# A change to a kernel

A Trainium2 kernel in Tile for eight cores. Each change is traced through the code before it is run; then its result is given, and at the end why.

## The inputs

From the reference program:

~~~python
kernel_name = 'mk_macaron_d1_jaxref_r4_87b581'
_drawn_inputs = setup_float32
def setup_float32(seed: int=0):
    np.random.seed(seed)
    _w = jnp.asarray
    def _L0_attn_setup():
        import jax, jax.numpy as jnp
        import numpy as np
        EPS = 1e-15
        HEAD_DIM = 32
        PAD_VAL = 1.0
        key = jax.random.key(0)
        k1, k2, k3, k4 = jax.random.split(key, 4)
        B, N, C = (2, 1024, 512)
        s = 1.0 / np.sqrt(C).astype(np.float32)
        x = jax.random.normal(k1, (B, N, C), jnp.float32)
        w_qkv = jax.random.normal(k2, (3 * C, C), jnp.float32) * s
        w_proj = jax.random.normal(k3, (C, C), jnp.float32) * s
        b_proj = jax.random.normal(k4, (C,), jnp.float32) * 0.01
        return {'x': x, 'w_qkv': w_qkv, 'w_proj': w_proj, 'b_proj': b_proj}
    _L0_attn_in = _L0_attn_setup()
    def _L0_ffn_setup():
        import jax, jax.numpy as jnp
        import numpy as np
        GROUP_SIZE = 64
        def ternary_quant(w_fp32, g=GROUP_SIZE):
            w = w_fp32.astype(jnp.bfloat16)
            w_g = w.reshape(-1, g)
            scale = jnp.clip(jnp.mean(jnp.abs(w_g), axis=-1, keepdims=True), 1e-08, None)
            q = jnp.clip(jnp.round(w_g / scale), -1, 1)
            w_hat = (q * scale).reshape(w.shape)
            return w + jax.lax.stop_gradient(w_hat - w)
        def rms_norm(x):
            eps = jnp.finfo(x.dtype).eps.astype(jnp.float32)
            xf = x.astype(jnp.float32)
            inv = jax.lax.rsqrt(jnp.mean(xf * xf, axis=-1, keepdims=True) + eps)
            return (xf * inv).astype(x.dtype)
        key = jax.random.key(0)
        k1, k2, k3 = jax.random.split(key, 3)
        B, S, D = (2, 512, 512)
        H = 4 * D
        x = jax.random.normal(k1, (B, S, D), dtype=jnp.float32).astype(jnp.bfloat16)
        w_gate_up = jax.random.normal(k2, (2 * H, D), dtype=jnp.float32) * 0.02
        w_proj = jax.random.normal(k3, (D, H), dtype=jnp.float32) * 0.02
        return {'x': x, 'w_gate_up': w_gate_up, 'w_proj': w_proj}
    _L0_ffn_in = _L0_ffn_setup()
    _d = {'L0_attn_x': _L0_attn_in['x'], 'L0_attn_w_qkv': _L0_attn_in['w_qkv'], 'L0_attn_w_proj': _L0_attn_in['w_proj'], 'L0_attn_b_proj': _L0_attn_in['b_proj'], 'L0_ffn_w_gate_up': _L0_ffn_in['w_gate_up'], 'L0_ffn_w_proj': _L0_ffn_in['w_proj']}
    _x0 = _d['L0_attn_x']
    _d['L0_attn_x'] = jax.random.normal(jax.random.fold_in(jax.random.key(0), 1), (4, 512, 512), dtype=_x0.dtype)
    del _x0
    return _d
def setup_float32(seed=0):
    import zlib
    import numpy as np
    out = dict(_drawn_inputs(seed))
    spreads = {}
    factors = {'L0_attn_b_proj': 6.522}
    for name, (base, spread) in spreads.items():
        noise = np.random.default_rng([zlib.crc32(name.encode()), seed]).standard_normal(out[name].shape)
        drawn = base * np.exp(spread * noise) if base else spread * noise
        out[name] = jnp.asarray(drawn.astype(out[name].dtype))
    for name, factor in factors.items():
        out[name] = (out[name] * factor).astype(out[name].dtype)
    return out
def setup_inputs():
    return {k: jnp.asarray(v).astype(jnp.bfloat16) for k, v in setup_float32(0).items()}
~~~

## The kernel

This version passes the check below.

~~~python
import numpy as np
import ml_dtypes
from concourse import bass, mybir
from concourse.libnrt import (
    PhysicalAddress,
    get_dma_mask_from_physical,
    logical_to_physical_core_id,
)
BF = mybir.dt.bfloat16
F32 = mybir.dt.float32
ACT = mybir.ActivationFunctionType
ALU = mybir.AluOpType
ENG = mybir.EngineType
TAIL = [(0, 256), (256, 128), (384, 128)]
PIECES = [(0, 1), (1, 2), (2, 4)]
LN_EPS = 1e-5
RMS_EPS = 1.1920928955078125e-07
DEN_EPS = 1e-15
def input_shard_spec():
    return {
        "L0_attn_x": ("core_a", ("core_b", "hbm"), None),
        "L0_ffn_w_gate_up": (("core_a", "core_b", "hbm"), None),
        "L0_ffn_w_proj": (None, ("core_a", "core_b", "hbm")),
        "L0_attn_w_proj": (("core_a", "core_b", "hbm"), None),
    }
def _consts():
    p = np.arange(128)
    ident = np.eye(128, dtype=np.float32)
    blk64 = (p[:, None] // 64 == p[None, :] // 64) / 128.0
    maskh = (p[:, None] // 32 == p[None, :] // 32) * 1.0
    mask4 = (p[:, None] // 32 == np.arange(4)[None, :]) * 1.0
    return np.concatenate([ident, blk64, maskh, mask4], axis=1).astype(ml_dtypes.bfloat16)
def _node_core(arm, rank):
    lg = arm.logical - arm.logical % 8 + rank
    return logical_to_physical_core_id(lg, arm.node_id_4, trn_type="TRN2")
def kernel(tc, ins, outs):
    nc = tc.nc
    x = ins["L0_attn_x"][:, :, :].flatten_outer_dims()
    wgu = ins["L0_ffn_w_gate_up"]
    wpf = ins["L0_ffn_w_proj"]
    wqkv = ins["L0_attn_w_qkv"]
    wpa = ins["L0_attn_w_proj"]
    bpa = ins["L0_attn_b_proj"]
    out = outs[0][:, :, :].flatten_outer_dims()
    consts_d = nc.inline_tensor(_consts(), name="consts_tab")
    PE, VE, SE, PO, SP = nc.tensor, nc.vector, nc.scalar, nc.gpsimd, nc.sync
    sb = tc.tile_pool(name="sb", bufs=1)
    wk = tc.tile_pool(name="wk", bufs=2)
    ps = tc.psum_pool(name="ps", bufs=1)
    with sb as sb, wk as wk, ps as ps, tc.manual_schedule():
        wraw = [sb.tile([128, 512], BF, name=f"wraw{i}") for i in range(4)]
        consts = sb.tile([128, 388], BF, name="consts")
        x0 = [sb.tile([128, 512], BF, name=f"x0_{t}") for t in range(2)]
        wpraw = sb.tile([128, 4, 256], BF, name="wpraw")
        awraw = [sb.tile([128, 512], BF, name=f"awraw{j}") for j in range(2)]
        bias_b = sb.tile([128, 512], BF, name="bias_b")
        SP.dma_start(out=wraw[0][:], in_=wgu[0:128, :])
        SE.dma_start(out=consts[:], in_=consts_d[:, :])
        SP.dma_start(out=x0[0][:], in_=x[0:128, :])
        SE.dma_start(out=x0[1][:], in_=x[128:256, :])
        for i in range(1, 4):
            SP.dma_start(out=wraw[i][:], in_=wgu[128 * i : 128 * (i + 1), :])
        SP.dma_start(out=wpraw[:], in_=wpf.rearrange("(t p) h -> p t h", p=128))
        pid = SP.partition_id()
        SP.dma_start(out=awraw[0][:], in_=wqkv[bass.ds(pid * 128, 128), :])
        SP.dma_start(out=awraw[1][0:64, :], in_=wqkv[bass.ds(pid * 64 + 1024, 64), :])
        SP.dma_start(out=awraw[1][64:128, :], in_=wpa[:, :])
        SP.dma_start(out=bias_b[:], in_=bpa[:].unsqueeze(0).to_broadcast([128, 512]))
        ident = consts[:, 0:128]
        blk64 = consts[:, 128:256]
        maskh = consts[:, 256:384]
        mask4 = consts[:, 384:388]
        gu_g = [sb.tile([128, 8, 4, 128], BF, name=f"gug{c}") for c in range(1, 4)]
        gu_m = [sb.tile([128, 4, 128], BF, name=f"gum{c}") for c in range(1, 4)]
        g0_g = [sb.tile([128, 8, b - a, 128], BF, name=f"g0g{h}") for h, (a, b) in enumerate(PIECES)]
        g0_m = [sb.tile([128, b - a, 128], BF, name=f"g0m{h}") for h, (a, b) in enumerate(PIECES)]
        wp_g = [sb.tile([128, 8, 512], BF, name=f"wpg{u}") for u in range(2)]
        wp_m = [sb.tile([128, 512], BF, name=f"wpm{u}") for u in range(2)]
        aw_g = sb.tile([128, 8, 2, 4, 128], BF, name="awg")
        aw_m = sb.tile([128, 2, 4, 128], BF, name="awm")
        kv_m = [sb.tile([128, 4, 33], BF, name=f"kvm{t}") for t in range(2)]
        kv_p = [sb.tile([128, 3, 4, 33], BF, name=f"kvp{t}") for t in range(2)]
        o_g = [sb.tile([128, 8, 512], BF, name="og0")] + [sb.tile([128, 8, 256], BF, name=f"og1{h}") for h in range(2)]
        warm = sb.tile([128, 512], BF, name="warm")
        ones1 = sb.tile([128, 1], BF, name="ones1")
        mhalf = sb.tile([128, 2], F32, name="mhalf")
        dum = sb.tile([128, 1], F32, name="dum")
        vaug = [[sb.tile([128, 8, 33], BF, name=f"vaug{t}{h}") for h in range(2)] for t in range(2)]
        PO.memset(warm[:], 0.0)
        VE.memset(ones1[:], 1.0)
        VE.memset(mhalf[:], -0.5)
        VE.memset(dum[:], 0.0)
        eps16 = sb.tile([128, 16], F32, name="eps16")
        VE.memset(eps16[:], DEN_EPS)
        for t in range(2):
            for h in range(2):
                PO.memset(vaug[t][h][:, :, 32:33], 1.0)
        SE.activation(dum[:], dum[:], ACT.Silu)
        def mm_bank():
            return ps.tile([128, 512], F32, name="mm", tag="mm", bufs=4)
        def tp_bank():
            return ps.tile([128, 4, 128], BF, name="tp", tag="tp", bufs=2)
        def warm_up(n):
            wb = ps.tile([128, 512], F32, name="big", tag="big", bufs=1)
            for _ in range(n):
                PE.matmul(wb[:], lhsT=warm[:, 0:128], rhs=warm[:], start=True, stop=True)
        shared = [t[:] for t in gu_g + g0_g + wp_g + [aw_g] + kv_p + o_g]
        with tc.collective(replica_groups=[list(range(8))], shared_outs=shared, sems=15) as cc:
            sems = list(cc.sems)
            def gather(dst, src, k):
                inc = cc.remote_dma_broadcast_einops(dst, src, remote_sem=sems[k], repeat="R p f -> S p R f")
                cc.wait_inc(sems[k], inc, acquire=[dst])
            def q_abs(tp, n):
                ab = wk.tile([128, 512], BF, name="q_ab", tag="q_ab", bufs=4)
                SE.activation(ab[:, :n], tp, ACT.Abs, scale=2.0)
                return ab
            def q_sgn(tp, n):
                sg = wk.tile([128, 512], BF, name="q_sg", tag="q_sg", bufs=4)
                SE.activation(sg[:, :n], tp, ACT.Sign)
                return sg
            def q_mean(ab, n):
                S = ps.tile([128, 512], F32, name="big", tag="big", bufs=1)
                PE.matmul(S[:, :n], lhsT=blk64, rhs=ab[:, :n], start=True, stop=True)
                return S
            def q_steps(dst, S, ab, sg, n, pool=False):
                sc = wk.tile([128, 512], BF, name="q_sc", tag="q_sc", bufs=2)
                u = wk.tile([128, 512], BF, name="q_u", tag="q_u", bufs=2)
                v = wk.tile([128, 512], BF, name="q_v", tag="q_v", bufs=2)
                VE.tensor_scalar(sc[:, :n], S[:, :n], 1e-8, None, ALU.max)
                (PO if pool else VE).tensor_tensor(v[:, :n], sg[:, :n], sc[:, :n], ALU.mult)
                if pool:
                    yield
                VE.tensor_tensor(u[:, :n], ab[:, :n], sc[:, :n], ALU.is_gt)
                if pool:
                    yield
                VE.tensor_tensor(dst, u[:, :n], v[:, :n], ALU.mult)
                yield
            def q_fin(*a):
                for _ in q_steps(*a):
                    pass
            def flat(ap):
                return ap.rearrange("p k n -> p (k n)")
            def gu_T(c):
                tp = tp_bank()
                for k in range(4):
                    PE.transpose(tp[:, k], wraw[c][:, 128 * k : 128 * (k + 1)], ident)
                return flat(tp[:])
            def wp_T(u):
                tp = tp_bank()
                for t in range(4):
                    PE.transpose(tp[:, t], wpraw[:, t, 128 * u : 128 * (u + 1)], ident)
                return flat(tp[:])
            def ln_stats(srcs):
                st = wk.tile([128, 2, 6], F32, name="ln_st", tag="ln_st", bufs=4)
                for i, s in enumerate(srcs):
                    VE.bn_stats(st[:, i, :], s)
                return st
            def ln_aggr(st, n):
                mv = wk.tile([128, 2], F32, name="ln_mv", tag="ln_mv", bufs=4)
                VE.bn_aggr(mv[:], st[:, 0:n, :])
                return mv
            def ln_rstd(mv):
                rs = wk.tile([128, 1], F32, name="ln_rs", tag="ln_rs", bufs=4)
                ve = wk.tile([128, 1], F32, name="ln_ve", tag="ln_ve", bufs=4)
                VE.tensor_scalar(ve[:], mv[:, 1:2], LN_EPS, None, ALU.add)
                PO.tensor_tensor(rs[:], ve[:], mhalf[:, 0:1], ALU.pow)
                return rs, ve
            def transpose4(src):
                tp = tp_bank()
                for k in range(4):
                    PE.transpose(tp[:, k], src[:, 128 * k : 128 * (k + 1)], ident)
                return tp
            def gu_w(j, R, k):
                if j == 0:
                    h = min(k, 2)
                    return g0_g[h][:, R, k - h, :], g0_g[h][:, R + 4, k - h, :]
                return gu_g[j - 1][:, R, k, :], gu_g[j - 1][:, R + 4, k, :]
            def wp_w(i):
                j, R = i // 4, i % 4
                return wp_g[j % 2][:, 2 * R + j // 2, :]
            def unit_mm(bank, i, xnT, ks, tok=slice(0, 256), half_w=256, off=0):
                for h in range(2):
                    for k in ks:
                        PE.matmul(
                            bank[:, 256 * h + off : 256 * h + off + half_w],
                            lhsT=gu_w(i // 4, i % 4, k)[h],
                            rhs=xnT[:, k, tok],
                            start=(k == 0 and (h == 0 or len(ks) == 4)),
                            stop=(k == 3),
                            skip_group_check=True,
                        )
            def unit_post(bank, hT_dst, sq_eng=PO):
                sl = wk.tile([128, 256], BF, name="f_sl", tag="f_sl", bufs=3)
                SE.activation(sl[:], bank[:, 0:256], ACT.Silu)
                VE.tensor_tensor(hT_dst, bank[:, 256:512], sl[:], ALU.mult)
                sq = wk.tile([128, 256], BF, name="f_sq", tag="f_sq", bufs=4)
                sq_eng.tensor_tensor(sq[:], hT_dst, hT_dst, ALU.mult)
                return sq
            def rms_inv(ssp, n):
                iv = wk.tile([128, 2], F32, name="f_iv", tag="f_iv", bufs=4)
                inv = wk.tile([128, 2], F32, name="f_inv", tag="f_inv", bufs=4)
                VE.tensor_scalar(iv[:, :n], ssp, 4.0 / 2048.0, 4.0 * RMS_EPS, ALU.mult, ALU.add)
                PO.tensor_tensor(inv[:, :n], iv[:, :n], mhalf[:, :n], ALU.pow)
                return inv
            warm_up(5)
            tps = []
            for h in range(2):
                tp = tp_bank()
                for k in range(2):
                    PE.transpose(tp[:, k], wraw[0][:, 128 * (2 * h + k) : 128 * (2 * h + k + 1)], ident)
                tps.append(flat(tp[:, 0:2, :]))
            abs0 = [q_abs(tps[h], 256) for h in range(2)]
            sg0 = [q_sgn(tps[h], 256) for h in range(2)]
            Sm = [None, None]
            for h in range(2):
                Sm[h] = mm_bank()
                PE.matmul(Sm[h][:, 0:256], lhsT=blk64, rhs=abs0[h][:, 0:256], start=True, stop=True)
            tp1 = gu_T(1)
            a1 = q_abs(tp1, 512), q_sgn(tp1, 512)
            S1 = q_mean(a1[0], 512)
            warm_bank = mm_bank()
            for _ in range(4):
                PE.matmul(warm_bank[:], lhsT=warm[:, 0:128], rhs=warm[:], start=True, stop=True)
            def piece(h, pool=False):
                a, b = PIECES[h]
                cs = slice(128 * (a % 2), 128 * (a % 2) + 128 * (b - a))
                return q_steps(flat(g0_m[h][:]), Sm[a // 2][:, cs], abs0[a // 2][:, cs], sg0[a // 2][:, cs], 128 * (b - a), pool)
            def piece_gather(h):
                gather(g0_g[h][:].rearrange("p R k n -> p R (k n)"), flat(g0_m[h][:]), h)
            st = [ln_stats([x0[t][:]]) for t in range(2)]
            mv = [ln_aggr(st[t], 1) for t in range(2)]
            ve2 = wk.tile([128, 2, 2], F32, name="ve2", tag="ve2", bufs=1)
            for t in range(2):
                VE.tensor_scalar(ve2[:, 0, t : t + 1], mv[t][:, 1:2], LN_EPS, None, ALU.add)
            PO.tensor_tensor(ve2[:, 1, :], ve2[:, 0, :], mhalf[:], ALU.pow)
            for _ in piece(0):
                pass
            piece_gather(0)
            xn = [wk.tile([128, 512], BF, name="ln_xn", tag="ln_xn", bufs=2) for t in range(2)]
            nb = wk.tile([128, 1], F32, name="ln_nb", tag="ln_nb", bufs=1)
            VE.scalar_tensor_tensor(nb[:], mv[1][:, 0:1], -1.0, ve2[:, 1, 1:2], ALU.mult, ALU.mult)
            VE.tensor_scalar(xn[0][:], x0[0][:], mv[0][:, 0:1], ve2[:, 1, 0:1], ALU.subtract, ALU.mult)
            SE.activation(xn[1][:], x0[1][:], ACT.Identity, bias=nb[:], scale=ve2[:, 1, 1:2])
            for _ in piece(1):
                pass
            piece_gather(1)
            xnT1 = sb.tile([128, 4, 256], BF, name="xnT1")
            for t in range(2):
                tpx = transpose4(xn[t])
                SE.activation(xnT1[:, :, 128 * t : 128 * (t + 1)], tpx[:], ACT.Copy)
            p2 = piece(2, True)
            c1 = q_steps(flat(gu_m[0][:]), S1, *a1, 512, True)
            next(p2)
            next(c1)
            next(p2)
            next(p2)
            piece_gather(2)
            next(c1)
            next(c1)
            gather(gu_g[0][:].rearrange("p R k n -> p R (k n)"), flat(gu_m[0][:]), 3)
            def prep_gu(c):
                tp = gu_T(c)
                return q_abs(tp, 512), q_sgn(tp, 512)
            def fin_gu(c, ab, sg):
                S = q_mean(ab, 512)
                q_fin(flat(gu_m[c - 1][:]), S, ab, sg, 512)
                gather(gu_g[c - 1][:].rearrange("p R k n -> p R (k n)"), flat(gu_m[c - 1][:]), c + 2)
            def prep_wp(u):
                tp = wp_T(u)
                return q_abs(tp, 512), q_sgn(tp, 512)
            def fin_wp(u, ab, sg):
                S = q_mean(ab, 512)
                q_fin(wp_m[u][:], S, ab, sg, 512)
                gather(wp_g[u][:], wp_m[u][:], 6 + u)
            def prep_aw():
                for j in range(2):
                    tp = tp_bank()
                    for k in range(4):
                        PE.transpose(tp[:, k], awraw[j][:, 128 * k : 128 * (k + 1)], ident)
                    SE.activation(aw_m[:, j], tp[:], ACT.Copy)
            def fin_aw():
                gather(aw_g[:].rearrange("p R j k n -> p R (j k n)"), aw_m[:].rearrange("p j k n -> p (j k n)"), 8)
            hT1 = sb.tile([128, 16, 256], BF, name="hT1")
            ssp = ps.tile([128, 2], F32, name="ss", tag="ss", bufs=1)
            pend = []
            def ss1(i, sq):
                for t in range(2):
                    PE.matmul(ssp[:, t : t + 1], lhsT=sq[:, 128 * t : 128 * (t + 1)], rhs=ones1[:], start=(i == 0 and t == 0), stop=(i == 15), skip_group_check=True)
            def post1(bank, i):
                pend.append((i, unit_post(bank, hT1[:, i, :], VE if i == 15 else PO)))
                if len(pend) > 3:
                    ss1(*pend.pop(0))
            a2 = prep_gu(2)
            banks = [mm_bank() for _ in range(4)]
            for i in range(4):
                unit_mm(banks[i], i, xnT1, (0,))
            S2 = q_mean(a2[0], 512)
            q_fin(flat(gu_m[1][:]), S2, *a2, 512)
            gather(gu_g[1][:].rearrange("p R k n -> p R (k n)"), flat(gu_m[1][:]), 4)
            for i in range(4):
                unit_mm(banks[i], i, xnT1, (1,))
            a3 = prep_gu(3)
            for i in range(4):
                unit_mm(banks[i], i, xnT1, (2, 3))
                post1(banks[i], i)
            fin_gu(3, *a3)
            w0 = prep_wp(0)
            w1 = []
            nxt = {7: prep_aw, 5: lambda: fin_wp(0, *w0), 6: lambda: w1.extend(prep_wp(1)), 8: lambda: fin_wp(1, *w1), 11: fin_aw}
            for i in range(4, 16):
                b = mm_bank()
                unit_mm(b, i, xnT1, range(4))
                post1(b, i)
                if i in nxt:
                    nxt[i]()
            x1 = [sb.tile([128, 512], BF, name=f"x1_{t}") for t in range(2)]
            x1b = [sb.tile([128, 512], BF, name=f"x1b_{t}") for t in range(2)]
            toks = [slice(128 * t, 128 * (t + 1)) for t in range(2)]
            st0 = wk.tile([128, 2, 6], F32, name="ln_st", tag="ln_st", bufs=4)
            for h in range(2):
                hs = slice(256 * h, 256 * (h + 1))
                op0 = mm_bank()
                for i in range(16):
                    PE.matmul(op0[:, 0:256], lhsT=hT1[:, i, toks[0]], rhs=wp_w(i)[:, hs], start=(i == 0), stop=(i == 15))
                    if h == 0 and i in (4, 8, 13):
                        ss1(*pend.pop(0))
                if h == 0:
                    inv = rms_inv(ssp[:], 2)
                VE.scalar_tensor_tensor(x1[0][:, hs], op0[:, 0:256], inv[:, 0:1], x0[0][:, hs], ALU.mult, ALU.add)
                VE.bn_stats(st0[:, h, :], x1[0][:, hs])
            xc = [wk.tile([128, 512], BF, name="ln_xn", tag="ln_xn", bufs=2) for t in range(2)]
            rst = [None, None]
            ept = [None, None]
            xcT = [sb.tile([128, 4, 128], BF, name=f"xcT{t}") for t in range(2)]
            def attn_ln_eps(t, rs, ve):
                rst[t] = rs
                PO.tensor_tensor(x1b[t][:], x1[t][:], bias_b[:], ALU.add)
                ep = wk.tile([128, 1], F32, name="a_ep", tag="a_ep", bufs=2)
                ept[t] = wk.tile([128, 16], BF, name="a_ept", tag="a_ept", bufs=2)
                PO.tensor_tensor(ep[:], ve[:], rs[:], ALU.mult)
                PO.tensor_scalar(ept[t][:], eps16[:], ep[:], None, ALU.mult)
            def halves_T(src, dst, both):
                tps = [tp_bank(), tp_bank()]
                for h in range(2):
                    for k in range(2):
                        PE.transpose(tps[h][:, k], src[:, 128 * (2 * h + k) : 128 * (2 * h + k + 1)], ident)
                SE.activation(dst[:, 0:2, :], tps[0][:, 0:2], ACT.Copy)
                if both:
                    VE.tensor_copy(dst[:, 2:4, :], tps[1][:, 0:2])
                else:
                    SE.activation(dst[:, 2:4, :], tps[1][:, 0:2], ACT.Copy)
            Ksb = sb.tile([128, 2, 512], BF, name="Ksb")
            qT = sb.tile([128, 2, 4, 128], BF, name="qT")
            kvb = [sb.tile([128, 4, 132], BF, name=f"kvb{t}") for t in range(2)]
            on = [sb.tile([128, 512], BF, name=f"on{t}") for t in range(2)]
            outT = [sb.tile([128, 4, 128], BF, name=f"outT{t}") for t in range(2)]
            x2 = [sb.tile([128, 512], BF, name=f"x2_{t}") for t in range(2)]
            xnT2 = [sb.tile([128, 4, 128], BF, name=f"xnT2_{t}") for t in range(2)]
            kps = {}
            def attn_k(t, ks=(0, 4)):
                if ks[0] == 0:
                    kps[t] = mm_bank()
                kp = kps[t]
                for k in range(*ks):
                    PE.matmul(kp[:], lhsT=xcT[t][:, k, :], rhs=aw_g[:, 4:8, 0, k, :], start=(k == 0), stop=(k == 3))
                if ks[1] == 4:
                    SE.activation(Ksb[:, t, :], kp[:], ACT.Relu, scale=rst[t][:])
            def attn_v(t, h):
                vp = mm_bank()
                for k in range(4):
                    PE.matmul(vp[:, 0:256], lhsT=xcT[t][:, k, :], rhs=aw_g[:, 4 * h : 4 * h + 4, 1, k, 0:64], start=(k == 0), stop=(k == 3))
                vv = vp[:, 0:256].rearrange("p (g e) -> p g e", e=32)
                if h == 0:
                    SE.activation(vaug[t][h][:, :, 0:32], vv, ACT.Copy, scale=rst[t][:])
                    return None
                return lambda: VE.tensor_scalar(vaug[t][h][:, :, 0:32], vv, rst[t][:], None, ALU.mult)
            def attn_kvstate(t):
                kvp = ps.tile([128, 4, 33], F32, name="big", tag="big", bufs=1)
                for g in range(4):
                    for h in range(4):
                        hd = 4 * g + h
                        PE.matmul(kvp[32 * h : 32 * h + 32, g, :], lhsT=Ksb[:, t, 32 * hd : 32 * hd + 32], rhs=vaug[t][hd // 8][:, hd % 8, :], start=True, stop=True, skip_group_check=True, tile_position=(0, 32 * h))
                SE.activation(kv_m[t][:], kvp[:], ACT.Copy)
                for arm in tc.SwitchCoreId([ENG.Pool], n=512):
                    me = arm.logical % 8
                    ph = _node_core(arm, me)
                    tot = 0
                    for d in range(1, 4):
                        q = me - me % 4 + (me + d) % 4
                        pq = _node_core(arm, q)
                        pa = PhysicalAddress.from_phys(pq)
                        m = get_dma_mask_from_physical(ph, pq)
                        cc.remote_dma(kv_p[t][:, d - 1], kv_m[t][:], remote_sem=sems[9 + t], pid=pa.pnc, routing_id=pa.rid, dma_engine_mask=m)
                        tot += bin(get_dma_mask_from_physical(pq, ph)).count("1")
                    cc.wait_inc(sems[9 + t], tot, acquire=[kv_p[t][:]])
            def attn_q(t):
                qp = mm_bank()
                for g in range(4):
                    for k in range(4):
                        PE.matmul(qp[:, 128 * g : 128 * g + 128], lhsT=aw_g[:, g, 0, k, :], rhs=xcT[t][:, k, :], start=(k == 0), stop=(k == 3))
                SE.activation(qT[:, t].rearrange("p g n -> p (g n)"), qp[:], ACT.Relu)
            def attn_state(t):
                s2 = wk.tile([128, 2, 4, 33], BF, name="s2", tag="s2", bufs=2)
                kvc = wk.tile([128, 4, 33], BF, name="kvc", tag="kvc", bufs=2)
                return [
                    lambda: VE.tensor_tensor(s2[:, 0], kv_m[t][:], kv_p[t][:, 0], ALU.add),
                    lambda: VE.tensor_tensor(s2[:, 1], kv_p[t][:, 1], kv_p[t][:, 2], ALU.add),
                    lambda: VE.tensor_tensor(kvc[:], s2[:, 0], s2[:, 1], ALU.add),
                    lambda: VE.tensor_tensor(
                        kvb[t][:, :, 128:132],
                        kvc[:, :, 32:33].to_broadcast([128, 4, 4]),
                        mask4.unsqueeze(1).to_broadcast([128, 4, 4]),
                        ALU.mult,
                    ),
                    lambda: VE.tensor_tensor(
                        kvb[t][:, :, 0:128].rearrange("p g (h e) -> p g h e", h=4),
                        kvc[:, :, 0:32].unsqueeze(2).to_broadcast([128, 4, 4, 32]),
                        maskh.rearrange("p (h e) -> p h e", h=4).unsqueeze(1).to_broadcast([128, 4, 4, 32]),
                        ALU.mult,
                    ),
                ]
            def attn_num(t):
                dnp = ps.tile([128, 16], F32, name="big", tag="big", bufs=1)
                PE.matmul(dnp[:], lhsT=ident, rhs=ept[t][:], start=True, stop=False, skip_group_check=True)
                for g in range(4):
                    PE.matmul(dnp[:, 4 * g : 4 * g + 4], lhsT=qT[:, t, g, :], rhs=kvb[t][:, g, 128:132], start=False, stop=True, skip_group_check=True)
                rc = wk.tile([128, 16], F32, name="a_dn", tag="a_dn", bufs=2)
                VE.reciprocal(rc[:], dnp[:])
                nm = mm_bank()
                for g in range(4):
                    PE.matmul(nm[:, 128 * g : 128 * (g + 1)], lhsT=qT[:, t, g, :], rhs=kvb[t][:, g, 0:128], start=True, stop=True)
                for h in range(2):
                    hs = slice(256 * h, 256 * (h + 1))
                    VE.tensor_tensor(
                        on[t][:, hs].rearrange("p (h e) -> p h e", e=32),
                        nm[:, hs].rearrange("p (h e) -> p h e", e=32),
                        rc[:, 8 * h : 8 * h + 8].unsqueeze(2).to_broadcast([128, 8, 32]),
                        ALU.mult,
                    )
            def out_proj(t, inject):
                pp = mm_bank()
                if inject:
                    PE.matmul(pp[:], lhsT=ident, rhs=x1b[t][:], start=True, stop=False)
                for k in range(4):
                    PE.matmul(pp[:], lhsT=outT[t][:, k, :], rhs=aw_g[:, :, 1, k, 64:128], start=(k == 0 and not inject), stop=(k == 3))
                return pp
            def ln2_stats(t, pp, inject):
                if inject:
                    st = ln_stats([pp[:]])
                    SE.activation(x2[t][:], pp[:], ACT.Copy)
                else:
                    VE.tensor_tensor(x2[t][:], pp[:], x1b[t][:], ALU.add)
                    st = ln_stats([x2[t][:]])
                mv = ln_aggr(st, 1)
                return mv, ln_rstd(mv)[0]
            def ln2_norm(t, mv, rs):
                xn = wk.tile([128, 512], BF, name="ln_xn", tag="ln_xn", bufs=2)
                VE.tensor_scalar(xn[:], x2[t][:], mv[:, 0:1], rs[:], ALU.subtract, ALU.mult)
                return xn
            D1 = [slice(0, 384), slice(384, 512)]
            def down1(bank, h, lo, hi):
                n = D1[h].stop - D1[h].start
                for i in range(lo, hi):
                    PE.matmul(bank[:, 0:n], lhsT=hT1[:, i, toks[1]], rhs=wp_w(i)[:, D1[h]], start=(i == 0), stop=(i == 15))
            st1 = wk.tile([128, 2, 6], F32, name="ln_st", tag="ln_st", bufs=4)
            def x1_half(bank, h):
                hs = D1[h]
                VE.scalar_tensor_tensor(x1[1][:, hs], bank[:, 0 : hs.stop - hs.start], inv[:, 1:2], x0[1][:, hs], ALU.mult, ALU.add)
                return lambda: VE.bn_stats(st1[:, h, :], x1[1][:, hs])
            def center(t, mv):
                VE.tensor_scalar(xc[t][:], x1[t][:], mv[:, 0:1], None, ALU.subtract)
            mv0 = ln_aggr(st0, 2)
            center(0, mv0)
            rs0, ve0 = ln_rstd(mv0)
            attn_ln_eps(0, rs0, ve0)
            b0 = mm_bank()
            down1(b0, 0, 0, 10)
            halves_T(xc[0], xcT[0], True)
            down1(b0, 0, 10, 12)
            attn_k(0)
            attn_v(0, 0)
            attn_v(0, 1)()
            down1(b0, 0, 12, 15)
            attn_kvstate(0)
            down1(b0, 0, 15, 16)
            x1_half(b0, 0)()
            b1 = mm_bank()
            down1(b1, 1, 0, 16)
            sv = attn_state(0)
            sv[0]()
            sv[1]()
            sv[2]()
            bn = x1_half(b1, 1)
            sv[3]()
            bn()
            mv1 = ln_aggr(st1, 2)
            center(1, mv1)
            sv[4]()
            rs1, ve1 = ln_rstd(mv1)
            attn_ln_eps(1, rs1, ve1)
            attn_q(0)
            halves_T(xc[1], xcT[1], False)
            attn_num(0)
            attn_k(1, (0, 3))
            tpo = [tp_bank(), tp_bank()]
            for h in range(2):
                for k in range(2):
                    PE.transpose(tpo[h][:, k], on[0][:, 128 * (2 * h + k) : 128 * (2 * h + k + 1)], ident)
                VE.tensor_copy(outT[0][:, 2 * h : 2 * h + 2, :], tpo[h][:, 0:2])
            attn_k(1, (3, 4))
            attn_v(1, 0)
            st20 = wk.tile([128, 2, 6], F32, name="ln_st", tag="ln_st", bufs=4)
            for h in range(2):
                hs = slice(256 * h, 256 * h + 256)
                pp = mm_bank()
                PE.matmul(pp[:, 0:256], lhsT=ident, rhs=x1b[0][:, hs], start=True, stop=False)
                for k in range(4):
                    PE.matmul(pp[:, 0:256], lhsT=outT[0][:, k, :], rhs=aw_g[:, 4 * h : 4 * h + 4, 1, k, 64:128], start=False, stop=(k == 3))
                VE.bn_stats(st20[:, h, :], pp[:, 0:256])
                SE.activation(x2[0][:, hs], pp[:, 0:256], ACT.Copy)
            mv20 = ln_aggr(st20, 2)
            rs20, _ = ln_rstd(mv20)
            v1b = attn_v(1, 1)
            v1b()
            attn_q(1)
            attn_kvstate(1)
            xn20 = wk.tile([128, 512], BF, name="ln_xn", tag="ln_xn", bufs=2)
            for h in range(2):
                hs = slice(256 * h, 256 * h + 256)
                VE.tensor_scalar(xn20[:, hs], x2[0][:, hs], mv20[:, 0:1], rs20[:], ALU.subtract, ALU.mult)
            halves_T(xn20, xnT2[0], True)
            def send(pieces):
                for arm in tc.SwitchCoreId([ENG.Pool], n=512):
                    me = arm.logical % 8
                    ph = _node_core(arm, me)
                    p0 = _node_core(arm, 0)
                    pa = PhysicalAddress.from_phys(p0)
                    for buf, sem in pieces:
                        if me:
                            cc.remote_dma(buf[:, me], buf[:, 0], remote_sem=sem, pid=pa.pnc, routing_id=pa.rid, dma_engine_mask=get_dma_mask_from_physical(ph, p0))
                        else:
                            tot = sum(bin(get_dma_mask_from_physical(_node_core(arm, q), p0)).count("1") for q in range(1, 8))
                            cc.wait_inc(sem, tot, acquire=[buf[:, 1:8]])
            def store(dst, src):
                with tc.If(pid == 0):
                    for a in range(2):
                        SP.dma_start(out=dst[:, a], in_=src[:, 4 * a : 4 * a + 4, :])
            outv = out.rearrange("(a t b p) f -> t p a b f", a=2, t=2, b=4)
            def gu2(t):
                hT = sb.tile([128, 16, 128], BF, name=f"hT2_{t}")
                ssp = ps.tile([128, 1], F32, name="ss", tag="ss", bufs=1)
                pend = []
                def ss(i, sq):
                    for a in range(2):
                        PE.matmul(ssp[:], lhsT=sq[:, 128 * a : 128 * (a + 1)], rhs=ones1[:], start=(i + a == 0), stop=(i + a == 15), skip_group_check=True)
                for i in range(0, 16, 2):
                    if t == 0:
                        if i == 4:
                            sv = attn_state(1)
                            for f in sv:
                                f()
                        if i == 8:
                            attn_num(1)
                        if i == 12:
                            halves_T(on[1], outT[1], False)
                        if i == 14:
                            pp1 = out_proj(1, False)
                    b = mm_bank()
                    for a in range(2):
                        unit_mm(b, i + a, xnT2[t], range(4), tok=slice(0, 128), half_w=128, off=128 * a)
                    pend.append((i, unit_post(b, hT[:, i : i + 2, :].rearrange("p a n -> p (a n)"), VE if i == 14 else PO)))
                    if len(pend) > 2:
                        ss(*pend.pop(0))
                if t == 0:
                    xn21.append(ln2_stats(1, pp1, False))
                return hT, ssp, pend, ss
            xn21 = []
            hT, ssp, pend, ss = gu2(0)
            op = mm_bank()
            for i in range(16):
                PE.matmul(op[:], lhsT=hT[:, i, :], rhs=wp_w(i), start=(i == 0), stop=(i == 15))
                if i in (5, 9):
                    ss(*pend.pop(0))
                if i == 13:
                    halves_T(ln2_norm(1, *xn21[0]), xnT2[1], True)
            inv = rms_inv(ssp[:], 1)
            VE.scalar_tensor_tensor(o_g[0][:, 0], op[:], inv[:, 0:1], x2[0][:], ALU.mult, ALU.add)
            send([(o_g[0][:], sems[11])])
            store(outv[0], o_g[0][:])
            hT, ssp, pend, ss = gu2(1)
            op = [mm_bank() for _ in TAIL]
            parts = []
            for h, (c, n) in enumerate(TAIL):
                hs = slice(c, c + n)
                for i in range(16):
                    PE.matmul(op[h][:, 0:n], lhsT=hT[:, i, :], rhs=wp_w(i)[:, hs], start=(i == 0), stop=(i == 15))
                    if (h, i) in ((0, 8), (0, 13)):
                        ss(*pend.pop(0))
                if h == 0:
                    inv = rms_inv(ssp[:], 1)
                og = o_g[1 + c // 256]
                part = og[:, :, c % 256 : c % 256 + n]
                VE.scalar_tensor_tensor(part[:, 0], op[h][:, 0:n], inv[:, 0:1], x2[1][:, hs], ALU.mult, ALU.add)
                parts.append((part, sems[12 + h]))
            send(parts)
            for h in range(2):
                store(outv[1][:, :, :, 256 * h : 256 * h + 256], o_g[1 + h][:])
~~~

## The check

Each version is built for the chip and then run in the instruction-level simulator with its race detector on. The run must end, and the outputs must be finite and agree with the reference within bounds. A version can fail by a data race, a semaphore race, a deadlock, NaN or inf, wrong values, a read of memory that it has not written, or a refusal by the build. The simulator fills memory that was never written with NaN and refuses most reads of bytes that still belong to an earlier tile. Tile gives a tile its slot at its first write; tiles of one tag take their slots in the order in which the code first writes them, while other ready work may be reordered; a deadlock over slots is found when the kernel is built. The race detector takes semaphore waits and drains, with what follows from them, as order. Queue order serves between TensorE's matmuls and transposes, except in the row-tile case below; on another engine it does not order a compute instruction's write after an earlier compute instruction's read, whatever the distance. It also counts as data races, when nothing orders them, two engines on one PSUM bank and 32-partition quadrant, reads included; two matmuls from different row tiles of one tiling mode into one bank and quadrant; and two Pool instructions in which different Q7 cores both read or both write the same 16 partitions, the cores being counted from each operand's start partition. A wait on an engine's compute instruction covers its earlier compute instructions. Most reads of SBUF or PSUM bytes last written under another tensor's name are refused, padding included.

## Change 1, to the kernel above

~~~diff
--- before.py
+++ after.py
@@ -1,5 +1,3 @@
-import numpy as np
-import ml_dtypes
 from concourse import bass, mybir
 from concourse.libnrt import (
     PhysicalAddress,
@@ -23,13 +21,6 @@
         "L0_ffn_w_proj": (None, ("core_a", "core_b", "hbm")),
         "L0_attn_w_proj": (("core_a", "core_b", "hbm"), None),
     }
-def _consts():
-    p = np.arange(128)
-    ident = np.eye(128, dtype=np.float32)
-    blk64 = (p[:, None] // 64 == p[None, :] // 64) / 128.0
-    maskh = (p[:, None] // 32 == p[None, :] // 32) * 1.0
-    mask4 = (p[:, None] // 32 == np.arange(4)[None, :]) * 1.0
-    return np.concatenate([ident, blk64, maskh, mask4], axis=1).astype(ml_dtypes.bfloat16)
 def _node_core(arm, rank):
     lg = arm.logical - arm.logical % 8 + rank
     return logical_to_physical_core_id(lg, arm.node_id_4, trn_type="TRN2")
@@ -42,22 +33,19 @@
     wpa = ins["L0_attn_w_proj"]
     bpa = ins["L0_attn_b_proj"]
     out = outs[0][:, :, :].flatten_outer_dims()
-    consts_d = nc.inline_tensor(_consts(), name="consts_tab")
     PE, VE, SE, PO, SP = nc.tensor, nc.vector, nc.scalar, nc.gpsimd, nc.sync
     sb = tc.tile_pool(name="sb", bufs=1)
     wk = tc.tile_pool(name="wk", bufs=2)
     ps = tc.psum_pool(name="ps", bufs=1)
     with sb as sb, wk as wk, ps as ps, tc.manual_schedule():
         wraw = [sb.tile([128, 512], BF, name=f"wraw{i}") for i in range(4)]
-        consts = sb.tile([128, 388], BF, name="consts")
         x0 = [sb.tile([128, 512], BF, name=f"x0_{t}") for t in range(2)]
         wpraw = sb.tile([128, 4, 256], BF, name="wpraw")
         awraw = [sb.tile([128, 512], BF, name=f"awraw{j}") for j in range(2)]
         bias_b = sb.tile([128, 512], BF, name="bias_b")
+        SP.dma_start(out=x0[0][:], in_=x[0:128, :])
         SP.dma_start(out=wraw[0][:], in_=wgu[0:128, :])
-        SE.dma_start(out=consts[:], in_=consts_d[:, :])
-        SP.dma_start(out=x0[0][:], in_=x[0:128, :])
-        SE.dma_start(out=x0[1][:], in_=x[128:256, :])
+        SP.dma_start(out=x0[1][:], in_=x[128:256, :])
         for i in range(1, 4):
             SP.dma_start(out=wraw[i][:], in_=wgu[128 * i : 128 * (i + 1), :])
         SP.dma_start(out=wpraw[:], in_=wpf.rearrange("(t p) h -> p t h", p=128))
@@ -66,10 +54,6 @@
         SP.dma_start(out=awraw[1][0:64, :], in_=wqkv[bass.ds(pid * 64 + 1024, 64), :])
         SP.dma_start(out=awraw[1][64:128, :], in_=wpa[:, :])
         SP.dma_start(out=bias_b[:], in_=bpa[:].unsqueeze(0).to_broadcast([128, 512]))
-        ident = consts[:, 0:128]
-        blk64 = consts[:, 128:256]
-        maskh = consts[:, 256:384]
-        mask4 = consts[:, 384:388]
         gu_g = [sb.tile([128, 8, 4, 128], BF, name=f"gug{c}") for c in range(1, 4)]
         gu_m = [sb.tile([128, 4, 128], BF, name=f"gum{c}") for c in range(1, 4)]
         g0_g = [sb.tile([128, 8, b - a, 128], BF, name=f"g0g{h}") for h, (a, b) in enumerate(PIECES)]
@@ -86,15 +70,28 @@
         mhalf = sb.tile([128, 2], F32, name="mhalf")
         dum = sb.tile([128, 1], F32, name="dum")
         vaug = [[sb.tile([128, 8, 33], BF, name=f"vaug{t}{h}") for h in range(2)] for t in range(2)]
-        PO.memset(warm[:], 0.0)
+        ident_t = sb.tile([128, 128], BF, name="ident")
+        blk64_t = sb.tile([128, 128], BF, name="blk64")
+        maskh_t = sb.tile([128, 128], BF, name="maskh")
+        ident, blk64, maskh = ident_t[:], blk64_t[:], maskh_t[:]
+        mask4 = maskh.rearrange("p (h e) -> p h e", e=32)[:, :, 0]
+        eps16 = sb.tile([128, 16], F32, name="eps16")
+        VE.memset(dum[:], 0.0)
+        VE.memset(warm[:], 0.0)
+        PO.memset(ident, 1.0)
+        PO.affine_select(out=ident, in_=ident, pattern=[[-1, 128]], compare_op=ALU.is_equal, fill=0.0, base=0, channel_multiplier=1)
+        VE.memset(blk64, 0.0)
+        for h in range(2):
+            VE.memset(blk64_t[64 * h : 64 * h + 64, 64 * h : 64 * h + 64], 1.0 / 128.0)
+        VE.memset(mhalf[:], -0.5)
         VE.memset(ones1[:], 1.0)
-        VE.memset(mhalf[:], -0.5)
-        VE.memset(dum[:], 0.0)
-        eps16 = sb.tile([128, 16], F32, name="eps16")
         VE.memset(eps16[:], DEN_EPS)
+        VE.memset(maskh, 0.0)
+        for h in range(4):
+            VE.memset(maskh_t[32 * h : 32 * h + 32, 32 * h : 32 * h + 32], 1.0)
         for t in range(2):
             for h in range(2):
-                PO.memset(vaug[t][h][:, :, 32:33], 1.0)
+                VE.memset(vaug[t][h][:, :, 32:33], 1.0)
         SE.activation(dum[:], dum[:], ACT.Silu)
         def mm_bank():
             return ps.tile([128, 512], F32, name="mm", tag="mm", bufs=4)
@@ -209,17 +206,20 @@
                 for k in range(2):
                     PE.transpose(tp[:, k], wraw[0][:, 128 * (2 * h + k) : 128 * (2 * h + k + 1)], ident)
                 tps.append(flat(tp[:, 0:2, :]))
-            abs0 = [q_abs(tps[h], 256) for h in range(2)]
-            sg0 = [q_sgn(tps[h], 256) for h in range(2)]
+            abs0, sg0 = [], []
+            for h in range(2):
+                abs0.append(q_abs(tps[h], 256))
+                sg0.append(q_sgn(tps[h], 256))
             Sm = [None, None]
             for h in range(2):
                 Sm[h] = mm_bank()
                 PE.matmul(Sm[h][:, 0:256], lhsT=blk64, rhs=abs0[h][:, 0:256], start=True, stop=True)
             tp1 = gu_T(1)
-            a1 = q_abs(tp1, 512), q_sgn(tp1, 512)
-            S1 = q_mean(a1[0], 512)
+            ab1 = q_abs(tp1, 512)
             warm_bank = mm_bank()
-            for _ in range(4):
+            PE.matmul(warm_bank[:], lhsT=warm[:, 0:128], rhs=warm[:], start=True, stop=True)
+            S1 = q_mean(ab1, 512)
+            for _ in range(2):
                 PE.matmul(warm_bank[:], lhsT=warm[:, 0:128], rhs=warm[:], start=True, stop=True)
             def piece(h, pool=False):
                 a, b = PIECES[h]
@@ -228,35 +228,35 @@
             def piece_gather(h):
                 gather(g0_g[h][:].rearrange("p R k n -> p R (k n)"), flat(g0_m[h][:]), h)
             st = [ln_stats([x0[t][:]]) for t in range(2)]
+            for _ in piece(0):
+                pass
+            piece_gather(0)
             mv = [ln_aggr(st[t], 1) for t in range(2)]
             ve2 = wk.tile([128, 2, 2], F32, name="ve2", tag="ve2", bufs=1)
             for t in range(2):
                 VE.tensor_scalar(ve2[:, 0, t : t + 1], mv[t][:, 1:2], LN_EPS, None, ALU.add)
             PO.tensor_tensor(ve2[:, 1, :], ve2[:, 0, :], mhalf[:], ALU.pow)
-            for _ in piece(0):
+            for _ in piece(1):
                 pass
-            piece_gather(0)
+            piece_gather(1)
             xn = [wk.tile([128, 512], BF, name="ln_xn", tag="ln_xn", bufs=2) for t in range(2)]
             nb = wk.tile([128, 1], F32, name="ln_nb", tag="ln_nb", bufs=1)
             VE.scalar_tensor_tensor(nb[:], mv[1][:, 0:1], -1.0, ve2[:, 1, 1:2], ALU.mult, ALU.mult)
             VE.tensor_scalar(xn[0][:], x0[0][:], mv[0][:, 0:1], ve2[:, 1, 0:1], ALU.subtract, ALU.mult)
             SE.activation(xn[1][:], x0[1][:], ACT.Identity, bias=nb[:], scale=ve2[:, 1, 1:2])
-            for _ in piece(1):
+            for _ in piece(2):
                 pass
-            piece_gather(1)
+            piece_gather(2)
             xnT1 = sb.tile([128, 4, 256], BF, name="xnT1")
+            tpx = [tp_bank() for _ in range(2)]
             for t in range(2):
-                tpx = transpose4(xn[t])
-                SE.activation(xnT1[:, :, 128 * t : 128 * (t + 1)], tpx[:], ACT.Copy)
-            p2 = piece(2, True)
-            c1 = q_steps(flat(gu_m[0][:]), S1, *a1, 512, True)
-            next(p2)
-            next(c1)
-            next(p2)
-            next(p2)
-            piece_gather(2)
-            next(c1)
-            next(c1)
+                for k in range(4):
+                    PE.transpose(tpx[k // 2][:, 2 * (k % 2) + t], xn[t][:, 128 * k : 128 * (k + 1)], ident)
+            for h in range(2):
+                SE.activation(xnT1[:, 2 * h : 2 * h + 2, :].rearrange("p k n -> p (k n)"), flat(tpx[h][:]), ACT.Copy)
+                if h == 0:
+                    a1 = ab1, q_sgn(tp1, 512)
+            q_fin(flat(gu_m[0][:]), S1, *a1, 512)
             gather(gu_g[0][:].rearrange("p R k n -> p R (k n)"), flat(gu_m[0][:]), 3)
             def prep_gu(c):
                 tp = gu_T(c)
~~~

### Trace

1. Hunks in order.
- Imports and `_consts()` go. `inline_tensor`, the `consts` tile and its DMA go.
- `x0[0]` now loads first. `x0[1]` moves from the SE queue to SP.
- New SBUF tiles `ident`, `blk64` and `maskh`, [128,128] bf16. `mask4` becomes a strided view of `maskh`. The constants are filled by VE memsets and by Pool memset plus `affine_select`. The `warm` and `vaug` memsets move from Pool to VE.
- `abs0`/`sg0` are interleaved per half. `tp1` gets only its Abs at first, and its Sign moves later. One warm matmul precedes `q_mean`, two follow.
- Pieces 0, 1 and 2 are finished in turn with no Pool step. Semaphores 0 to 3 keep their gathers.
- `xnT1` is built from two `tp` banks, `tpx[0]` and `tpx[1]`, open together. `q_sgn(tp1, 512)` is issued between the two copies out of them.

2. Removed names. `np` and `ml_dtypes` were used only in `_consts()`, which is gone. `consts` was read only through the four views, and all four are redefined before `warm_up(5)`. `transpose4` stays defined and unused, so nothing dangles.

3. Identity. `PO.memset(ident, 1.0)` writes all 128 columns. `affine_select` with `pattern=[[-1, 128]]`, `channel_multiplier=1`, base 0 forms p - j, keeps 1 where that is zero and fills 0.0 elsewhere. Row 0 keeps column 0, row 64 column 64, row 127 column 127. Both are Pool instructions on SBUF over the same partitions, so each Q7 core rereads only its own 16. Tile tracks the tile's read-after-write and inserts the wait. The values are those of `np.eye`.

4. Other constants. `blk64_t[64*h:64*h+64, 64*h:64*h+64]` gives 1/128, exact in bf16, over the zeros of `VE.memset(blk64, 0.0)`. `maskh_t` takes four 32-square blocks starting at partitions 0, 32, 64, 96. `mask4` picks columns 0, 32, 64, 96: partition 40 has 1 in column 32 only, which matches p//32 == 1. Its shape is [128,4], as `mask4.unsqueeze(1).to_broadcast([128, 4, 4])` needs. The overlapping memsets are VE writes to one tile, which Tile orders. No byte is read unwritten.

5. Are `warm` and `vaug` safe on VE? `warm` is fully written before `warm_up(5)` in code, and PE's read of it is a tracked dependency. The `vaug` memset touches column 32 only, while `attn_v` later writes columns 0:32, so all 33 columns exist for the `attn_kvstate` matmuls.

6. Piece order. `Sm[0]` serves pieces 0 and 1 (columns 0:128 and 128:256), and `Sm[1]` serves piece 2. With `pool=False`, `q_steps` yields once after the last write, so each loop completes it. `q_sc`, `q_u` and `q_v` have two slots, and each step frees its own before the third use. Semaphores 0, 1, 2, 3 each keep one gather, so no increment can meet another's wait.

7. The `big` and `mm` banks. `warm_up` takes `big` and `S1` takes it next; its last reader is `q_fin(flat(gu_m[0][:]), S1, *a1, 512)`, before `S2` exists. `mm` runs `Sm[0]`, `Sm[1]`, `warm_bank`, then `banks[0]` in the fourth slot; the later ones wait on instructions already issued. The Abs tile `ab1` is the third `q_ab` of four, and the Sign tile is the third `q_sg` of four.

8. Shape of the new `xnT1`. The write is `tpx[k // 2][:, 2 * (k % 2) + t]`. For k=3, t=1 that is `tpx[1]` block 3, columns 384:512. The copy for h=1 sends it to k=3, tokens 128:256, since the flattened position is 256*1+128. For k=0, t=0 it is block 0 of `tpx[0]`. The layout agrees with the old one.

9. The `tp` slots, `bufs=2`. First writes in code order: `tps[0]` slot 0, `tps[1]` slot 1, `tp1`, `tpx[0]`, `tpx[1]`. `tps[0]` has two readers, Abs and Sign, both issued in the new per-half loop, so `tp1` takes slot 0. `tps[1]` frees the same way, so `tpx[0]` takes slot 1. `tpx[1]` needs slot 0, hence every reader of `tp1` done. Those are `ab1 = q_abs(tp1, 512)`, already issued, and `q_sgn(tp1, 512)`, moved down. Does the move close a circle?

10. PE order from the loop:
- t=0: k=0 and k=1 into `tpx[0]`; k=2 is the first write of `tpx[1]`; k=3.
- t=1: k=0 and k=1 into `tpx[0]`; k=2 and k=3 into `tpx[1]`.

SE order: the copy of `flat(tpx[0][:])`, then `q_sgn(tp1, 512)`, then the copy of `tpx[1]`. The first copy reads all four blocks of `tpx[0]`, so it needs t=1, k=0 and k=1.

In that order t=0, k=2 waits for the Sign. The Sign stands behind the first copy on SE. That copy needs t=1, k=0 and 1, which stand behind t=0, k=2 on PE. The circle is closed. In the old code Sign was issued right after Abs, and each `tpx` was copied out before the next was taken.

11. Can reordering open the circle? Sign depends only on `tp1`, so a scheduler free to lift it past the first copy would free slot 0. Lifting t=1, k=0 and 1 past t=0, k=2 would also do it. The kernel body, however, stands in `tc.manual_schedule()`, and its text is interleaved by hand step by step, which points to issue in written order. The lines defining that call are not printed, so this link is an inference. ScalarE's queue is strict FIFO and matmuls start and complete in program order, as the Trainium skill's TensorE page states, so the chip itself will not lift either one.

12. Remaining places. `x0[1]` on SP is only a queue change. `a1` is set when h is 0, before `q_fin`. There is no net SBUF growth.

13. Ranking. Constants, values, semaphores and shapes hold. The one fault is the slot circle between `tpx[1]` and `tp1`. Under written order it is certain and would be found at the build, before any simulation. It disappears only if ready work may pass the blocked transpose or the first copy. The forecast is a deadlock, with real doubt left by the unprinted scheduling mode.

Verdict before the run: it deadlocks (chance of passing: 36 in 100).

### Result

The version deadlocked.

~~~text
concourse.bass_interp.DeadlockException: Deadlock detected!
Tile tp_272 (needed by I-275, InstMatmult from kernel.py::254) is waiting for a slot of tag 'tp' (without tag= or offset=, a tile's tag is its name) of pool 'ps' (bufs=2); all of that tag's slots are held by tp_212, tp_271.
If the tiles on a line above must be live at the same time, raise bufs= for their tag or give some of them another tag.
Core 0, ins I-276, InstMatmult from kernel.py::254 deadlocked waiting for instruction I-275, InstMatmult from kernel.py::254 to start in instruction I-276
Core 0, ins I-277, InstMatmult from kernel.py::254 deadlocked waiting for instruction I-276, InstMatmult from kernel.py::254 to start in instruction I-277
Core 0, ins I-281, InstActivation from kernel.py::256 deadlocked waiting for instruction I-278, InstMatmult from kernels/tile_ow
~~~

## Trying a fix

Steps 9 and 10 already found it. I-275 is t=0, k=2, first writer of `tp_272` (`tpx[1]`); `tp_212` is `tp1`, `tp_271` is `tpx[0]`. I-276 and I-277 queue behind it, and I-281 is the first copy. A repair must place all `tpx[0]` writes before I-275.

~~~diff
--- before.py
+++ after.py
@@ -250,6 +250,6 @@
             xnT1 = sb.tile([128, 4, 256], BF, name="xnT1")
             tpx = [tp_bank() for _ in range(2)]
-            for t in range(2):
-                for k in range(4):
+            for k in range(4):
+                for t in range(2):
                     PE.transpose(tpx[k // 2][:, 2 * (k % 2) + t], xn[t][:, 128 * k : 128 * (k + 1)], ident)
             for h in range(2):
~~~

With `k` outside, the four transposes into `tpx[0]` precede the first into `tpx[1]`. The first copy can run, then the Sign, which frees the slot of `tp1`. Block positions, slot counts and space stay the same, and the two-bank layout and late Sign remain. The new order needs `xn[1]` earlier, but nothing producing it depends on these transposes. The remaining risk is a fault in the new constants or gather order that the deadlock hid. Chance of passing: 90 in 100.

The patched version passed the check.

The run confirms that filling `tpx[0]` completely before `tpx[1]` is first written opens the circle, and that no second fault lay behind it in the check; the patched version was not run on a chip. The patch cures the fault and adds no wait. It keeps the two open banks and the late Sign. It gives up only the token-first order: the second transpose now reads `xn[1]`, where the fifth was the first to do so. The words before the patch that a repair must place all `tpx[0]` writes before I-275 are too strict: issuing the Sign of `tp1` before the first copy would also open the circle, since the slot of `tp1` would then be freed without any work on `tpx[0]`.

## Why change 1 failed

The rule is the one stated under the check: a tile takes its slot at its first write, and tiles of one tag are first written in code order. With two `tp` slots, if the first copy, the reader of `tpx[0]`, stands before the last reader of `tp1`, that copy may not need work queued behind the first write of `tpx[1]`.

On a chip. The build stops while the instructions are being ordered, so no program exists and nothing reaches a chip.

The trace in hindsight. Steps 9 and 10 decided it: the two-slot count, then the order of the transposes and the Sign.

Step 11 inferred that `tc.manual_schedule()` issues in written order, because its lines are not printed. The failing run bears that out for this place: the Sign did not pass the first copy, and the later transposes did not pass the blocked one. The patched version kept the Sign between the copies and passed, so the late Sign was harmful only together with the alternating fill. That pass also agrees with steps 3 to 8, which found the constants, gathers and layout sound.

To carry over. When a reader of a pool tile is moved later, count the tag's slots and check whether the next first write in that tag waits for this reader, while the reader queues behind an instruction that needs work after that write. Two tiles filled alternately before either is copied out make this likelier; filling the first completely before the second is begun can be enough.
